# A change to a kernel

A Trainium2 kernel in raw Bass. Each change is traced through the code before it is run; then its result is given, and at the end why.

## The inputs

From the reference program:

~~~python
kernel_name = 'mk_sandwich_d2_jaxref_r4_3179f4'
~~~

The reference program's inputs, by name, type and shape:

~~~text
L0_attn_x: float32 [2, 1024, 1024]
L0_attn_Win: float32 [128, 1024]
L0_attn_bin: float32 [128]
L0_attn_ln1_w: float32 [4, 128]
L0_attn_ln1_b: float32 [4, 128]
L0_attn_phz_re: float32 [4, 128]
L0_attn_phz_im: float32 [4, 128]
L0_attn_lc_re: float32 [4, 128]
L0_attn_lc_im: float32 [4, 128]
L0_attn_sc_lin: float32 [4, 128]
L0_attn_ln2_w: float32 [4, 128]
L0_attn_ln2_b: float32 [4, 128]
L0_attn_W1: float32 [4, 512, 128]
L0_attn_b1: float32 [4, 512]
L0_attn_W2: float32 [4, 128, 512]
L0_attn_b2: float32 [4, 128]
L0_attn_lnl_w: float32 [128]
L0_attn_lnl_b: float32 [128]
L0_attn_Wout: float32 [1024, 128]
L0_attn_bout: float32 [1024]
L0_ffn_w1q: float32 [2752, 256]
L0_ffn_a1: float32 [2, 1024]
L0_ffn_b1: float32 [2752, 2]
L0_ffn_w3q: float32 [2752, 256]
L0_ffn_a3: float32 [2, 1024]
L0_ffn_b3: float32 [2752, 2]
L0_ffn_w2q: float32 [1024, 688]
L0_ffn_a2: float32 [2, 2752]
L0_ffn_b2: float32 [1024, 2]
L1_attn_Wq: float32 [1024, 1024]
L1_attn_Wkv: float32 [1024, 512]
L1_attn_Wo: float32 [1024, 1024]
L1_attn_bo: float32 [1024]
L1_ffn_W_org: float32 [1024, 1024]
L1_ffn_lora_down: float32 [8, 1024, 64]
L1_ffn_lora_up: float32 [8, 64, 1024]
L1_ffn_lora_keys: float32 [8, 128]
L1_ffn_Wq: float32 [128, 1024]
~~~

## The kernel

This version passes the check below. Parts that the changes do not touch are left out, as marked.

~~~python
from contextlib import ExitStack
import numpy as np
import concourse.bass as bass
from concourse import mybir
F32 = mybir.dt.float32
F32R = mybir.dt.float32r
ACT = mybir.ActivationFunctionType
ALU = mybir.AluOpType
AX = mybir.AxisListType.X
MUL, ADD, SUB = ALU.mult, ALU.add, ALU.subtract
NT = 16
D = 1024
# ... lines 13 to 21 left out
class Sig:
    def __init__(self, k, name, by=1, of=None, n=0):
        self.s = of.s if of else k.ctx.enter_context(k.nc.semaphore("s_" + name))
        self.by, self.n = by, n + (of.n if of else 0)
    def __call__(self, n):
        return self.s, (self.n + n) * self.by
# ... lines 28 to 39 left out
class K:
    def __init__(self, nc, ctx, io, out):
# ... lines 42 to 51 left out
        self.cst_in = Sig(self, "cst_in", 16)
        self.mh = Sig(self, "mh")
        self.mine = {e: Own(Sig(self, "own_" + e)) for e in ("act", "dve")}
        self.bar = Sig(self, "bar")
# ... lines 56 to 59 left out
        self.ldx = [Sig(self, f"ldx{i}", 16) for i in range(4)]
        self.stx = [Sig(self, f"stx{i}", 16) for i in range(4)]
        self.sty = [Sig(self, f"sty{i}", 16) for i in range(4)]
# ... lines 63 to 66 left out
    def sigs(self, pre, names):
        return [Sig(self, pre + n) for n in names.split()]
    def bank(self, b, n=1):
        return self.PS[:, 512 * b:512 * (b + n)]
# ... lines 71 to 166 left out
def load_bias(e, own, bias, ones, buf, loaded, sig):
# ... lines 168 to 174 left out
    e.tensor_tensor(bias[32:33, :], buf[32:33, :], bias[32:33, :].bitcast(F32), SUB).then_inc(sig.s, 1)
class StageA:
    def __init__(self, k, x_src, x_dst, xn_dst):
# ... lines 178 to 201 left out
        self.ldw = {n: Sig(k, "a_ld" + n, 16) for n in ("vec", "win", "rest", "bout")}
# ... lines 203 to 215 left out
    def plan(self):
# ... lines 217 to 220 left out
        for q in range(4):
            s = []
            for l in range(4):
# ... lines 224 to 229 left out
                for m in range(4):
                    s.append(("act", .65, "hid", 4 * l + m))
                    if m < 2:
                        s.append(("pe", .85, "up", 4 * l + m + 2))
                s += [("pe", 3.4, "down", l), ("dve", .6, "add", l)]
            steps.append(s + ln(8))
# ... lines 236 to 240 left out
        while any(at[q] < len(steps[q]) for q in range(4)):
# ... lines 242 to 254 left out
            self.order[e].append((name, q, i))
# ... lines 256 to 455 left out
    def dve(self, e):
# ... lines 457 to 463 left out
        e.tensor_tensor(self.win_l[:, :, :], self.xin[3][:, :].rearrange("p (c n) -> p c n", c=8),
                        self.win_h[:, :, :].bitcast(F32), SUB).then_inc(self.winl.s, 1)
        for i in range(NT + 2):
# ... lines 467 to 478 left out
            if i >= 2:
# ... lines 480 to 483 left out
                e.tensor_tensor(xl[:, :, cols], k.bank(2 * (t % 2), 2).rearrange("p (c n) -> p c n", c=8),
                                xh[:, :, cols].bitcast(F32), SUB).then_inc(self.xl.s, 1)
# ... lines 486 to 500 left out
    def phasors(self, e, own):
# ... lines 502 to 521 left out
        own(e.tensor_tensor(i1, t1, t2, SUB))
# ... lines 523 to 530 left out
    def dve_tab_all(self, e, own, level):
# ... lines 532 to 543 left out
        own(e.tensor_tensor(self.cosT[:, :, n:2 * n], T[2], T[0], SUB))
        own(e.tensor_tensor(self.sinT[:, :, n:2 * n], T[3], T[1], ADD))
        self.square(e, own, cn, sn)
    def square(self, e, own, cn, sn):
# ... lines 548 to 552 left out
        own(e.tensor_tensor(self.sm[:, 12, :], e2, e3, SUB))
# ... lines 554 to 558 left out
    def dve_tab(self, e, own, which):
# ... lines 560 to 564 left out
        for l in ls:
            own(e.scalar_tensor_tensor(out=self.cosT[:, l, n:2 * n], in0=self.cosT[:, l, 0:n], scalar=cn[:, l:l + 1],
                                       in1=self.tmp[:, l % 2, 0, 0:n], op0=MUL, op1=SUB))
# ... lines 568 to 639 left out
class StageB:
    def __init__(self, k, x_src, xn_src, x_dst, xn_dst):
# ... lines 642 to 666 left out
        self.ldn = [Sig(k, f"b_ldn{i}", 16) for i in range(2)]
        self.ldw = Sig(k, "b_ldw", 16)
        (self.zero_s, self.whi_s, self.wlo_s, self.tr_s, self.xt_s, self.fold_s, self.usb_s, self.xsum_s, self.xhi_s,
         self.xlo_s, self.low_s, self.lowc_s, self.lowd_s, self.up_s, self.silu_s, self.gate_s, self.g4_s, self.g1_s,
         self.ghi_s, self.glo_s, self.lora_s, self.u2c_s, self.sel2_s, self.s2hi_s, self.s2lo_s, self.down_s) = k.sigs(
            "b_", "zero whi wlo tr xt fold usb xsum xhi xlo low lowc lowd up silu gate g4 g1 ghi glo lora u2c sel2 "
# ... lines 673 to 959 left out
    def dve_piece(self, e, p):
# ... lines 961 to 964 left out
        e.tensor_tensor(lo, src, hi.bitcast(F32), SUB).then_inc(self.wlo_s.s, 1)
    def dve_prep(self, e, own, n, j):
        t, par = 2 * n + j // 3, n % 2
        if j == 6:
            o3 = self.k.bank(5).rearrange("p (v n) -> p v n", v=2)
            e.wait_ge(*self.lowc_s(n + 1))
            e.tensor_tensor(self.ux[64:96, par, :, :], o3[64:96], self.ur[64:96, :, :].bitcast(F32), SUB
                            ).then_inc(self.lowd_s.s, 1)
        elif j % 3 == 2:
# ... lines 974 to 986 left out
            e.tensor_tensor(self.xsl[:, par, :, cols], xs, self.xsh[:, par, :, cols].bitcast(F32), SUB
# ... lines 988 to 992 left out
    def dve_fold(self, e, n, r):
# ... lines 994 to 1005 left out
        e.tensor_tensor(self.gfl[0:rows, r, :], gf, self.gfh[0:rows, r, :].bitcast(F32), SUB).then_inc(self.glo_s.s, 1)
    def dve_s2(self, e, n):
        e.wait_ge(*self.s2hi_s(n + 1))
        e.tensor_tensor(self.gfl[64:96, 5, :], self.k.bank(5)[64:96, 0:256], self.gfh[64:96, 5, :].bitcast(F32), SUB
# ... lines 1010 to 1046 left out
                if s == 8 and n > 0:
                    T.dve_x_nm(e, 2 * n - 1)
                if 4 <= s <= 10 and n < 7:
                    self.dve_prep(e, own, n + 1, s - 4)
        self.dve_fold(e, 7, 5)
        self.dve_s2(e, 7)
        self.dve_down(e, own, 14, y)
        e.wait_ge(*self.down_s(16))
        T.dve_y(e, own, 15, y)
        T.dve_x(e, own, 14)
        T.dve_y_nm(e, 15)
        T.add(e, 15)
        T.dve_x_nm(e, 14)
        T.dve_x(e, own, 15)
        T.dve_x_nm(e, 15)
    def dve_down(self, e, own, t, y):
        T = self.tail
        e.wait_ge(*self.down_s(t + 1))
        T.dve_y(e, own, t, y)
        T.dve_y_nm(e, t)
        T.add(e, t)
    def pool(self, e):
        T = self.tail
        for t in range(NT):
            T.pool_y(e, t)
            if t < 14:
                T.pool_x(e, t)
        T.pool_x(e, 14)
        T.pool_x(e, 15)
ROUNDS = [(kt, max(128 * kt, 512 * half), 512 * half + 512) for half in range(2) for kt in range(4 * half + 4)]
MAXES = [(t, s, min(128 * t + 128, s + 512)) for t in range(8) for s in range(0, 128 * t + 128, 512)]
SCALE = float(1.0 / 32 ** 0.5)
SLOTS = [(r, g) for r in range(12) for g in range(4)]
HEADS = (0, 2, 4, 6, 1, 3, 5, 7)
LEAD = 12
def q_slots(first, step0, second, step1):
    return [first + step0 * n for n in range(8)] + [second + step1 * n for n in range(8)]
def q_job(o):
    return o, q_slots(48 * o - 112, 2, 48 * o - 94, 2), (48 * o - 95, 48 * o - 73)
JOBS = [("K0", None, None), ("K1", None, None), (0, None, None), (1, None, None), (2, None, None)]
JOBS += [q_job(3), q_job(4), q_job(5), (6, q_slots(172, 2, 188, 2), (194, 204)),
         ("K2", q_slots(208, 1, 217, 1), (217, 226)), (7, q_slots(230, 1, 239, 1), (241, 248)), q_job(8), q_job(9), q_job(10),
         ("K3", q_slots(405, 1, 414, 1), (414, 423)), (11, q_slots(427, 1, 436, 2), (436, 452)), q_job(12), q_job(13),
         q_job(14), q_job(15)]
JOB = {job[0]: n for n, job in enumerate(JOBS)}
RELOAD = [239 + 3 * n for n in range(8)] + [263 + 3 * n for n in range(8)]
class StageC:
    def __init__(self, k, xn_src):
        self.k, self.xn_src = k, xn_src
        nc = k.nc
        with ExitStack() as ctx:
            def sb(name, shape, dt=F32):
                return ctx.enter_context(nc.sbuf_tensor("c_" + name, shape, dt))
            self.xth, self.xtl = sb("xth", [128, 8, 1024], F32R), sb("xtl", [128, 8, 1024], F32R)
            self.K4, self.Q4 = sb("K4", [128, 8, 1024], F32R), sb("Q4", [128, 12, 1024], F32R)
            self.V = sb("V", [128, 8, 2, 8, 32])
            self.qh, self.ql = sb("qh", [128, 2, 512], F32R), sb("ql", [128, 512], F32R)
            self.wh, self.wl = sb("wh", [128, 8, 128], F32R), sb("wl", [128, 8, 128], F32R)
            self.mT = [sb(f"mT{i}", [32, 128], F32R) for i in range(2)]
            self.cH, self.cS = sb("cH", [128, 1024]), sb("cS", [128, 1024])
            self.raw = sb("raw", [128, 8, 128])
            with ExitStack() as early:
                self.x1l = early.enter_context(nc.sbuf_tensor("c_x1l", [128, 4, 1024], F32R))
                xin = [early.enter_context(nc.sbuf_tensor(f"c_xin{i}", [128, 1024], F32)) for i in range(2)]
                self.wh2, self.wl2 = (early.enter_context(nc.sbuf_tensor(f"c_w{i}2", [128, 8, 128], F32R)) for i in "hl")
            self.P, self.S = sb("P", [128, 3, 4, 512]), sb("S", [128, 4, 512])
        self.maskw = k.maskw
        self.mc = k.cmat[:, 0:64].rearrange("p (i g t) -> p i g t", i=2, g=4)
        self.rs = k.cmat[:, 64:80]
        self.xin = [xin[0][:, :], xin[1][:, :], self.cH[:, :], self.cS[:, :]]
        self.x1h, self.x1m = self.Q4[:, 0:8, :], self.Q4[:, 8:12, :]
        self.raws = {1: self.V[:, 6:8, :, :, :].rearrange("p a b g d -> p (a b g d)").rearrange("p (c n) -> p c n", c=8)}
        self.wvh = [self.K4[:, 4 * q, :].rearrange("p (c n) -> p c n", c=4) for q in range(2)]
        self.wvl = [self.K4[:, 4 * q + 2, :].rearrange("p (c n) -> p c n", c=4) for q in range(2)]
        self.x1_d = nc.dram_tensor("x1_d", (2, 128, 8, 1024), F32, kind="Internal").ap()
        (self.given_s, self.xtr_s, self.xhi_s, self.xlo_s, self.vmm_s, self.vcp_s, self.qmm_s, self.qhi_s, self.qlo_s,
         self.whi_s, self.wlo_s, self.amax_s, self.mx_s, self.mtr_s, self.mtc_s, self.score_s, self.exp_s, self.diag_s,
         self.psum_s, self.pv_s, self.sum_s, self.evv_s, self.evs_s, self.rec_s, self.mul_s) = k.sigs(
            "c_", "given xtr xhi xlo vmm vcp qmm qhi qlo whi wlo amax mx mtr mtc score exp diag psum pv sum evv evs rec mul")
        self.x0 = [k.used["x"][i] + k.extra[i] for i in range(4)]
        for i in range(4):
            k.extra[i] += 4
        self.wld = [Sig(k, f"c_wld{i}", 16) for i in range(2)]
        self.placed = [Sig(k, f"c_placed{g}", 16) for g in range(4)]
        self.k4 = Sig(k, "c_k4", 16)
        self.mrow = [Sig(k, f"c_mrow{i}", 16) for i in range(2)]
        self.den, self.ctx = [Sig(k, f"c_den{i}", 16) for i in range(2)], [Sig(k, f"c_ctx{i}", 16) for i in range(2)]
        self.x1st, self.x1ld = Sig(k, "c_x1st", 16), [Sig(k, f"c_x1ld{i}", 16) for i in range(2)]
        self.tables()
    def tables(self):
        self.step_at, self.evac_at, self.place_at, self.split_at = {}, {}, {}, {}
        for n, (what, slots, place) in enumerate(JOBS):
            if slots:
                for q, S in enumerate(slots):
                    self.step_at[S] = (n, q)
                self.evac_at[slots[7] + 1], self.evac_at[slots[15] + 1] = (n, 0), (n, 1)
                self.place_at[place[0]], self.place_at[place[1]] = (n, 0), (n, 1)
                self.split_at[slots[15] + 2] = n + 1
        turns = [(0, a) for a in range(48)] + [(0, 48)] + [(1, a) for a in range(LEAD)]
        for o in range(16):
            for s in range(48):
                A = 48 * o + s + 48 + LEAD
                if A < 768:
# ... lines 1150 to 1157 stand in the diff
    def turn_bank(self, o, a):
        return self.k.bank((3, 4, 6)[self.turn[o, a] % 3])
    def ldx(self, i, n):
        s = self.k.ldx[i]
        return s(self.x0[i] + n)
    def weight(self, n):
        io = self.k.io
        if n < 2:
            return io["wv"][:, 128 * n:128 * n + 128]
        what = JOBS[n - 1][0]
        if n == 2 or what in ("K2", "K3"):
            b = 0 if n == 2 else 1
            return io["wk"][:, 128 * b:128 * b + 128]
        j = HEADS[what % 8]
        return io["wq"][:, 128 * j:128 * j + 128]
    @staticmethod
    def piece_of(n):
        return 2 if n < 2 else n + 1
    @staticmethod
    def job_bank(n, part):
# ... lines 1178 to 1183 stand in the diff
            return [self.k4(24 * int(what[1]) + 12 * part + 12)]
        return [self.placed[g](6 * what + 3 * part + 3) for g in range(4)]
    @staticmethod
    def adds(o, r):
        return 10 * o + (max(r, 1) if r < 4 else max(r, 5) - 1)
    def sp_w(self, e, n):
        if n < len(JOBS) + 1:
            if n > 1:
                e.wait_ge(*self.wlo_s(1 if n == 2 else n))
            e.dma_start(self.raws.get(n, self.raw[:, :, :]), self.weight(n).rearrange("(c p) n -> p c n", p=128)).then_inc(self.wld[n % 2].s, 16)
    def sp_x(self, e, u):
        t = (u + 8) % 16
        if u >= 4:
            e.wait_ge(*self.xtr_s(u - 3))
        e.dma_start(self.xin[u % 4], self.xn_src[128 * t:128 * t + 128, :]).then_inc(self.k.ldx[u % 4].s, 16)
    def sp_place(self, e, n, part):
        what = JOBS[n][0]
        c = slice(512 * part, 512 * part + 512)
        e.wait_ge(*self.qlo_s(2 * n + part + 1))
        if what in ("K0", "K1", "K2", "K3"):
            first = (1, 0, 0, 1)[int(what[1])]
            if what == "K1":
                e.wait_ge(*self.given_s(3))
            elif what != "K0":
                e.wait_ge(*self.score_s(192 if what == "K2" else 384))
# ... lines 1209 to 1215 stand in the diff
        if o == 0:
            e.wait_ge(*self.x1st(16))
        if o >= 3:
            e.wait_ge(*self.score_s(48 * (o - 2)))
# ... lines 1220 to 1226 stand in the diff
        if o >= 3:
            e.wait_ge(*self.score_s(48 * (o - 2)))
        q = 4 * (o % 3)
        e.dma_start(self.Q4[96:97, q:q + 4, :].bitcast(F32).rearrange("a q (t n) -> a (q t) n", n=128),
                    self.mT[o % 2][:, :].bitcast(F32)).then_inc(self.mrow[o % 2].s, 16)
    def sp_finish(self, e, E, step):
        k, den, c = self.k, self.den[E % 2], slice(512 * (E % 2), 512 * (E % 2) + 512)
        sums, recs = k.sum_d[4 * E:4 * E + 4, :], k.rec_d[4 * E:4 * E + 4, :]
        n = 7 * (E // 2)
        if step == 0:
            e.wait_ge(*self.evs_s(E + 1))
            e.dma_start(sums, self.cS[0:128:32, c]).then_inc(den.s, 16)
        elif step == 1:
            e.wait_ge(*den(n + 1))
            if E > 0:
                e.wait_ge(*self.den[1 - E % 2](7 * ((E - 1) // 2) + 3))
            e.dma_start(self.rs[:, :], sums.rearrange("a (x y) -> (a x) y", y=16)).then_inc(den.s, 16)
        elif step == 2:
            e.wait_ge(*self.rec_s(E + 1))
            e.dma_start(recs.rearrange("a (x y) -> (a x) y", y=16), self.rs[:, :]).then_inc(den.s, 16)
        elif step == 3:
            e.wait_ge(*den(n + 3))
            for q in range(4):
                e.dma_start(self.cS[32 * q:32 * q + 32, c], recs[q, :].partition_broadcast(32)).then_inc(den.s, 16)
        else:
            b, j = E // 16, HEADS[E % 16 // 2]
# ... lines 1253 to 1259 stand in the diff
    def sp(self, e):
        self.sp_x(e, 0)
        self.sp_w(e, 0)
        self.sp_w(e, 1)
        for u in range(1, 4):
            self.sp_x(e, u)
        self.sp_w(e, 2)
        for u in range(4, 16):
            self.sp_x(e, u)
            if u == 11:
                self.sp_w(e, 3)
            if u >= 14:
                self.sp_place(e, 0, u - 14)
        self.sp_w(e, 4)
        for part in range(2):
            self.sp_place(e, 1, part)
        for n in (2, 3):
            for part in range(2):
                self.sp_place(e, n, part)
            self.sp_w(e, n + 3)
        self.sp_place(e, 4, 0)
        self.sp_mrow(e, 0)
        self.sp_place(e, 4, 1)
        self.sp_w(e, 7)
        for o in range(16):
            for s in range(48):
                S = 48 * o + s
                for step in range(5):
                    E = self.finish_at(S, step)
                    if E is not None:
                        self.sp_finish(e, E, step)
                if S in self.place_at:
                    self.sp_place(e, *self.place_at[S])
                if S in self.split_at:
                    self.sp_w(e, self.split_at[S] + 2)
                if s == 40 and o < 15:
                    self.sp_mrow(e, o + 1)
        self.sp_finish(e, 30, 4)
        for step in range(5):
            self.sp_finish(e, 31, step)
        for i in range(2):
            e.wait_ge(*self.ctx[i](16))
    def pe_x(self, e, u):
        k, bk = self.k, 2 * (u % 2)
        e.wait_ge(*self.ldx(u % 4, u // 4 + 1))
        if u >= 2:
            e.wait_ge(*self.xlo_s(u - 1))
        for c in range(8):
            m = e.transpose(k.PS[:, 512 * bk + 128 * c:512 * bk + 128 * c + 128], self.xin[u % 4][:, 128 * c:128 * c + 128],
                            k.ident)
        m.then_inc(self.xtr_s.s, 1)
    def x_of(self, early, c, cols):
        if early:
            return self.x1h[:, c, cols], (self.x1m if c < 4 else self.x1l)[:, c % 4, cols]
        return self.xth[:, c, cols], self.xtl[:, c, cols]
    def pe_v(self, e, u):
        o = self.k.bank(4 + u % 2)[:, 0:256]
        cols = slice(128 * (u % 8), 128 * (u % 8) + 128)
        e.wait_ge(*self.xlo_s(u + 1))
        if u == 0:
            e.wait_ge(*self.wlo_s(2))
        if u >= 2:
            e.wait_ge(*self.vcp_s(u - 1))
        for c in range(8):
            h, l = self.x_of(u < 8, c, cols)
            wh, wl = self.wvh[c // 4][:, c % 4, :], self.wvl[c // 4][:, c % 4, :]
            e.matmul(o, h, wh, start=c == 0, stop=False)
            e.matmul(o, h, wl, start=False, stop=False)
            m = e.matmul(o, l, wh, start=False, stop=c == 7)
        m.then_inc(self.vmm_s.s, 1)
    def pe_job(self, e, n, q):
        what, slots, _ = JOBS[n]
        part, c = q // 8, q % 8
        if c == 0:
            if part == 0:
                e.wait_ge(*self.wlo_s(self.piece_of(n) + 1))
            if what == 8:
                e.wait_ge(*self.x1ld[part](8))
            if slots:
                e.wait_ge(*self.qlo_s(2 * n + part))
            elif n > 0:
                e.wait_ge(*self.qlo_s(2 * n + part - 1))
            if n == 1 and part == 0:
                e.wait_ge(*self.vcp_s(16))
        cols = slice(512 * part, 512 * part + 512)
        o = self.k.bank(self.job_bank(n, part))
        h, l = self.x_of(what == "K0", c, cols)
        wh, wl = self.w(self.piece_of(n))
        e.matmul(o, wh[:, c, :], h, start=c == 0, stop=False)
        e.matmul(o, wh[:, c, :], l, start=False, stop=False)
        m = e.matmul(o, wl[:, c, :], h, start=False, stop=c == 7)
        if c == 7:
            m.then_inc(self.qmm_s.s, 1)
    def pe_turn(self, e, o, a):
        n = self.turn[o, a]
        if n >= 3:
            o2, a2 = self.turns[n - 3]
            if a2 >= 49:
                e.wait_ge(*self.evs_s(2 * o2 + (1 if a2 == 49 else 0)))
            else:
                e.wait_ge(*(self.mtc_s(o2 + 1) if a2 == 48 else self.mx_s(48 * o2 + a2 + 1)))
        return self.turn_bank(o, a)
    def pe_amax(self, e, o, a):
        g, (t, lo, hi) = a // 12, MAXES[a % 12]
        if a % 12 == 0:
            e.wait_ge(*self.placed[g](6 * (o + 1)))
        if a == 0 and o in (0, 8, 12):
            e.wait_ge(*self.k4({0: 48, 8: 72, 12: 96}[o]))
        bank = self.pe_turn(e, o, a)
        e.matmul(bank[:, 0:hi - lo], self.Q4[0:96, 4 * (o % 3) + g, 128 * t:128 * t + 128],
                 self.K4[0:96, HEADS[o % 8], lo:hi], start=True, stop=True).then_inc(self.amax_s.s, 1)
    def pe_mrow(self, e, o):
        e.wait_ge(*self.mx_s(48 * o + 48))
        bank = self.pe_turn(e, o, 48)
        e.transpose(bank[0:32, 0:128], self.mc[:, o % 2, :, :].rearrange("p g t -> p (g t)"), self.k.ident
                    ).then_inc(self.mtr_s.s, 1)
    def pe_score(self, e, o, r, g):
        kt, lo, hi = ROUNDS[r]
        i = 48 * o + 4 * r + g
        if r == 0 and g == 0:
            e.wait_ge(*self.mrow[o % 2](o // 2 + 1))
        if i >= 3:
            e.wait_ge(*self.exp_s(i - 2))
        e.matmul(self.k.bank(i % 3)[:, 0:hi - lo], self.K4[0:97, HEADS[o % 8], 128 * kt:128 * kt + 128],
                 self.Q4[0:97, 4 * (o % 3) + g, lo:hi], start=True, stop=True).then_inc(self.score_s.s, 1)
    def pe_pv(self, e, o, r):
        k, (kt, lo, hi) = self.k, ROUNDS[r]
        half = lo // 512
        E = 2 * o + half
        e.wait_ge(*self.exp_s(48 * o + 4 * r + 4))
        if lo == 128 * kt:
            e.wait_ge(*self.diag_s(8 * o + kt + 1))
        if kt == 0 and E > 0:
            e.wait_ge(*self.evv_s(E))
        P = self.P[:, (12 * o + r) % 3, :, :]
        for g in range(4):
            m = e.matmul(k.bank(5)[32 * g:32 * g + 32, lo - 512 * half:512], self.V[:, kt, o // 8, HEADS[o % 8], :],
                         P[:, g, 0:hi - lo], start=kt == 0, stop=kt == 4 * half + 3, skip_group_check=True)
        m.then_inc(self.pv_s.s, 1)
    @staticmethod
    def sum_turn(E):
        return (E // 2, 49) if E % 2 == 0 else (E // 2 + 1, 50)
    def pe_sum(self, e, E):
        k = self.k
        e.wait_ge(*self.psum_s(self.adds(E // 2, (3, 11)[E % 2])))
        bank = self.pe_turn(e, *self.sum_turn(E))
        for g in range(4):
            m = e.matmul(bank[32 * g:32 * g + 32, :], k.ones[:, 0:32], self.S[:, g, :], start=True, stop=True,
                         skip_group_check=True)
        m.then_inc(self.sum_s.s, 1)
    def pe(self, e):
        for u in range(18):
            if u < 16:
                self.pe_x(e, u)
            if u > 1:
                self.pe_v(e, u - 2)
            if u in (10, 11):
                for q in range(8):
                    self.pe_job(e, 0, 8 * (u - 10) + q)
        for n in (1, 2):
            for q in range(16):
                self.pe_job(e, n, q)
        ahead = [(0, a) for a in range(48)] + [(1, a) for a in range(LEAD)]
        for q in range(32):
            self.pe_job(e, 3 + q // 16, q % 16)
            for o, a in ahead[max(0, 5 * (q - 8) // 2):max(0, 5 * (q - 7) // 2)]:
                self.pe_amax(e, o, a)
                if a == 47:
                    self.pe_mrow(e, 0)
        for o in range(16):
            for s, (r, g) in enumerate(SLOTS):
                S = 48 * o + s
                self.pe_score(e, o, r, g)
                A = S + 48 + LEAD
                if A < 768:
                    self.pe_amax(e, A // 48, A % 48)
                if s == 38 and o < 15:
# ... lines 1437 to 1448 stand in the diff
        if n < len(JOBS) + 1:
            e.wait_ge(*self.wld[n % 2](n // 2 + 1))
            if n < 2:
                raw = self.raws.get(n, self.raw[:, :, :])
                for q in range(2):
                    m = e.copy(self.wvh[q][:, :, 128 * n:128 * n + 128], raw[:, 4 * q:4 * q + 4, :])
                m.then_inc(self.whi_s.s, 1)
                return
            if n >= 4:
                e.wait_ge(*self.qmm_s(2 * n - 4 if n < 7 else 2 * n - 2))
            e.copy(self.w(n)[0][:, :, :], self.raw[:, :, :]).then_inc(self.whi_s.s, 1)
    def act_x(self, e, u):
        cols = slice(128 * (u % 8), 128 * (u % 8) + 128)
        e.wait_ge(*self.xtr_s(u + 1))
        e.copy((self.x1h if u < 8 else self.xth)[:, :, cols], self.k.bank(2 * (u % 2), 2).rearrange("p (c n) -> p c n", c=8)
               ).then_inc(self.xhi_s.s, 1)
    def act_v(self, e, u):
        e.wait_ge(*self.vmm_s(u + 1))
        src = self.k.bank(4 + u % 2)[:, 0:256]
        e.copy(self.V[:, u % 8, :, (u // 8 + 1) % 2:8:2, :], src.rearrange("p (b g d) -> p b g d", b=2, g=4)
               ).then_inc(self.vcp_s.s, 1)
    def act_job(self, e, n, part):
        e.wait_ge(*self.qmm_s(2 * n + part + 1))
        if n > 0:
            for w in self.done(n - 1, part):
                e.wait_ge(*w)
        e.copy(self.qh[:, part, :], self.k.bank(self.job_bank(n, part))).then_inc(self.qhi_s.s, 1)
    def act_mrow(self, e, o):
        e.wait_ge(*self.mtr_s(o + 1))
        if o >= 2:
            e.wait_ge(*self.mrow[o % 2](o // 2))
        e.copy(self.mT[o % 2][:, :], self.turn_bank(o, 48)[0:32, 0:128]).then_inc(self.mtc_s.s, 1)
    def act_x1(self, e, n):
        part, q, low = n // 8, n // 2 % 4, n % 2
        c = slice(512 * part, 512 * part + 512)
        e.wait_ge(*self.xlo_s(4 * part + 4))
        x = (self.x1m if q < 2 else self.x1l)[:, 2 * q % 4:2 * q % 4 + 2, c] if low else self.x1h[:, 2 * q:2 * q + 2, c]
        e.dma_start(self.x1_d[low, :, 2 * q:2 * q + 2, c], x.bitcast(F32)).then_inc(self.x1st.s, 16)
    def act_reload(self, e, n):
        part, q, low = n // 8, n // 2 % 4, n % 2
        c = slice(512 * part, 512 * part + 512)
        e.wait_ge(*self.qmm_s(2 * JOB[7] + part + 1))
        e.dma_start((self.xtl if low else self.xth)[:, 2 * q:2 * q + 2, c].bitcast(F32), self.x1_d[low, :, 2 * q:2 * q + 2, c]
                    ).then_inc(self.x1ld[part].s, 16)
    def act_exp(self, e, o, r, g):
        kt, lo, hi = ROUNDS[r]
        i, R = 48 * o + 4 * r + g, 12 * o + r
        e.wait_ge(*self.score_s(i + 1))
        if g == 0 and R >= 3:
            e.wait_ge(*self.pv_s(R - 2))
            e.wait_ge(*self.psum_s(self.adds(*divmod(R - 3, 12))))
        e.activation(self.P[:, R % 3, g, 0:hi - lo], self.k.bank(i % 3)[:, 0:hi - lo], ACT.Exp, scale=SCALE).then_inc(self.exp_s.s, 1)
    def act_evac(self, e, E, sums):
        c = slice(512 * (E % 2), 512 * (E % 2) + 512)
        if sums:
            e.wait_ge(*self.sum_s(E + 1))
            if E >= 2:
                e.wait_ge(*self.mul_s(E - 1))
            e.copy(self.cS[:, c], self.turn_bank(*self.sum_turn(E))).then_inc(self.evs_s.s, 1)
            return
        e.wait_ge(*self.pv_s(12 * (E // 2) + (4, 12)[E % 2]))
        if E >= 2:
            e.wait_ge(*self.ctx[E % 2](E // 2))
        e.copy(self.cH[:, c], self.k.bank(5)).then_inc(self.evv_s.s, 1)
    def act(self, e):
        for u in range(19):
            if u < 16:
                self.act_x(e, u)
            if u == 0:
                self.act_w(e, 0)
                self.act_w(e, 1)
            if u in (6, 12):
                self.act_w(e, 2 if u == 6 else 3)
            if u >= 3:
                self.act_v(e, u - 3)
            if u in (12, 13):
                self.act_job(e, 0, u - 12)
            if 6 <= u < 14:
                self.act_x1(e, 2 * u - 12)
                self.act_x1(e, 2 * u - 11)
        for n in range(1, 5):
            for part in range(2):
                self.act_job(e, n, part)
                if n == 4 and part == 0:
                    self.act_mrow(e, 0)
            if n < 4:
                self.act_w(e, n + 3)
# ... lines 1536 to 1550 stand in the diff
                    self.act_w(e, self.split_at[S] + 1)
                if S in RELOAD:
                    self.act_reload(e, RELOAD.index(S))
                if s == 39 and o < 15:
                    self.act_mrow(e, o + 1)
        for sums in range(2):
            self.act_evac(e, 31, sums)
    def dve_w(self, e, n):
        if n < len(JOBS) + 1:
            e.wait_ge(*self.whi_s(n + 1))
            if n < 2:
                c = slice(128 * n, 128 * n + 128)
                raw = self.raws.get(n, self.raw[:, :, :])
                for q in range(2):
                    m = e.tensor_tensor(self.wvl[q][:, :, c], raw[:, 4 * q:4 * q + 4, :], self.wvh[q][:, :, c].bitcast(F32), SUB)
                m.then_inc(self.wlo_s.s, 1)
                return
            wh, wl = self.w(n)
            e.tensor_tensor(wl[:, :, :], self.raw[:, :, :], wh[:, :, :].bitcast(F32), SUB).then_inc(self.wlo_s.s, 1)
    def dve_x(self, e, u):
        cols = slice(128 * (u % 8), 128 * (u % 8) + 128)
        src = self.k.bank(2 * (u % 2), 2).rearrange("p (c n) -> p c n", c=8)
        e.wait_ge(*self.xhi_s(u + 1))
        if u < 8:
            e.tensor_tensor(self.x1m[:, :, cols], src[:, 0:4, :], self.x1h[:, 0:4, cols].bitcast(F32), SUB)
            e.tensor_tensor(self.x1l[:, :, cols], src[:, 4:8, :], self.x1h[:, 4:8, cols].bitcast(F32), SUB).then_inc(self.xlo_s.s, 1)
        else:
# ... lines 1578 to 1587 stand in the diff
        n = hi - lo
        m, r = self.mc[:, o % 2, g, t:t + 1], self.turn_bank(o, a)[:, 0:n]
        e.wait_ge(*self.amax_s(48 * o + a + 1))
        if a == 0 and o >= 2:
            e.wait_ge(*self.mtr_s(o - 1))
        if hi < 128 * t + 128:
            e.tensor_reduce(m, r, AX, ALU.max).then_inc(self.mx_s.s, 1)
            return
        if lo > 0:
            e.wait_ge(*self.mx_s(48 * o + a))
        e.tensor_tensor_reduce(out=r, in0=r, in1=self.maskw[:, 512 - n:512], scale=1.0, scalar=m if lo > 0 else -3.0e38,
                               op0=ADD, op1=ALU.max, accum_out=m).then_inc(self.mx_s.s, 1)
    def dve_rec(self, e, E):
        e.wait_ge(*self.den[E % 2](7 * (E // 2) + 2))
        e.reciprocal(self.rs[:, :], self.rs[:, :]).then_inc(self.rec_s.s, 1)
    def dve(self, e):
        k = self.k
        for u in range(16):
            self.dve_x(e, u)
            if u == 0:
                self.dve_w(e, 0)
                self.dve_w(e, 1)
                e.memset(self.maskw[:, 0:384], 0.0).then_inc(self.given_s.s, 1)
            if u in (6, 12):
                self.dve_w(e, 2 if u == 6 else 3)
            if u in (12, 13):
                self.dve_job(e, 0, u - 12)
        e.wait_ge(*self.vmm_s(16))
        e.memset(self.K4[96:97, 0:8:2, :].bitcast(F32), -1.0).then_inc(self.given_s.s, 1)
        e.memset(self.K4[96:97, 1:8:2, :].bitcast(F32), -1.0).then_inc(self.given_s.s, 1)
        e.wait_ge(*self.given_s(3))
        for n in (1, 2):
            for part in range(2):
                self.dve_job(e, n, part)
            self.dve_w(e, n + 3)
        ahead = [(0, a) for a in range(48)] + [(1, a) for a in range(LEAD)]
        for q in range(32):
            for o, a in ahead[max(0, 5 * (q - 8) // 2):max(0, 5 * (q - 7) // 2)]:
                self.dve_amax(e, o, a)
            if q % 8 == 7:
                self.dve_job(e, 3 + q // 16, q % 16 // 8)
            if q == 15:
                self.dve_w(e, 6)
        for o in range(16):
            for s in range(48):
                S = 48 * o + s
                A = S + 48 + LEAD
                if A < 768:
                    self.dve_amax(e, A // 48, A % 48)
                if S in self.evac_at:
                    self.dve_job(e, *self.evac_at[S])
                if S in self.split_at:
                    self.dve_w(e, self.split_at[S] + 1)
                E = self.finish_at(S, 2)
                if E is not None:
                    self.dve_rec(e, E)
        self.dve_rec(e, 31)
    def pool_mul(self, e, E):
        c = slice(512 * (E % 2), 512 * (E % 2) + 512)
        e.wait_ge(*self.den[E % 2](7 * (E // 2) + 7))
        e.tensor_tensor(self.cH[:, c], self.cH[:, c], self.cS[:, c], MUL).then_inc(self.mul_s.s, 1)
    def pool(self, e):
        S, adds = self.S, 0
        for o in range(16):
            for r, (kt, lo, hi) in enumerate(ROUNDS):
                P, E = self.P[:, (12 * o + r) % 3, :, :], 2 * o + r // 4 - r // 8
                n, at = hi - lo, lo - 512 * (lo // 512)
                e.wait_ge(*self.exp_s(48 * o + 4 * r + 4))
                if lo == 128 * kt:
                    e.affine_select(out=P[:, :, 0:128], in_=P[:, :, 0:128], compare_op=ALU.is_ge, fill=0.0, base=0,
                                    pattern=[[0, 4], [1, 128]], channel_multiplier=-1).then_inc(self.diag_s.s, 1)
                if kt == 0:
                    continue
                if r == 8 and o > 0:
                    self.pool_mul(e, 2 * o - 1)
                if r == 11:
                    self.pool_mul(e, 2 * o)
                before = S
                if kt == 1:
                    before = self.P[:, (12 * o + r - 1) % 3, :, :]
# ... lines 1668 to 1673 left out
                elif at > 0:
                    e.tensor_copy(S[:, :, 0:at], before[:, :, 0:at])
                e.tensor_tensor(S[:, :, at:512], before[:, :, at:512], P[:, :, 0:n], ADD).then_inc(self.psum_s.s, 1)
                adds += 1
        self.pool_mul(e, 31)
class StageO:
    def __init__(self, k, x_src, x_dst, xn_dst):
# ... lines 1681 to 1695 left out
        self.ldw = [Sig(k, f"o_ldw{i}", 16) for i in range(4)]
        self.ldi = [Sig(k, f"o_ldi{i}", 16) for i in range(3)]
        self.ldb, k.ldd = Sig(k, "o_ldb", 16), Sig(k, "o_ldd", 16)
# ... lines 1699 to 1781 left out
    def dve(self, e):
# ... lines 1783 to 1785 left out
        for c in range(8):
            e.wait_ge(*self.whi(c + 1))
            e.tensor_tensor(self.wl[:, c, :], self.stg[c][:, :], self.wh[:, c, :].bitcast(F32), SUB).then_inc(self.wlo.s, 1)
        for i in range(1, NT + 6):
# ... lines 1790 to 1799 left out
            if i - 1 < NT:
# ... lines 1801 to 1803 left out
                e.tensor_tensor(l[:, :, :], self.inr[t % 3][:, :].rearrange("p (c n) -> p c n", c=8), h[:, :, :].bitcast(F32), SUB
# ... lines 1805 to 1811 left out
class StageD:
    def __init__(self, k, old, x_src, xn_src, x_dst):
        self.k, self.xn_src = k, xn_src
        nc = k.nc
        with ExitStack() as ctx:
# ... lines 1817 to 1826 left out
            self.xT.append((sb("h1", [128, 8, 128], F32R), sb("l1", [128, 8, 128], F32R)))
        self.wos = [self.wo, self.yr[0], self.yr[1]]
        self.ldo = [Sig(k, "d_ldo", 16, old.ldw[i], 2) for i in range(3)]
        self.ldi = [Sig(k, "d_ldi", 16, old.ldi[i], (6, 5)[i]) for i in range(2)]
        (self.cd, self.cp, self.ca, self.ups, self.eff, self.sum, self.tr) = k.sigs(
            "d_", "cd cp ca ups eff sum tr")
        self.whi, self.wlo = Sig(k, "d_whi", 1, old.whi, 8), Sig(k, "d_wlo", 1, old.wlo, 8)
        self.xhi, self.xlo, self.out = (Sig(k, "d_out", 1, s, NT) for s in (old.xhi, old.xlo, old.out))
# ... lines 1835 to 1983 left out
    def dve_chunk(self, e, c):
# ... lines 1985 to 1991 left out
        e.tensor_tensor(l[:, c % 8, :], wo, h[:, c % 8, :].bitcast(F32), SUB).then_inc(self.wlo.s, 1)
    def dve(self, e):
# ... lines 1994 to 2005 left out
        for i in range(1, NT + 4):
# ... lines 2007 to 2014 left out
            if i - 1 < NT:
# ... lines 2016 to 2018 left out
                e.tensor_tensor(l[:, :, :], k.bank(0, 2).rearrange("p (c n) -> p c n", c=8), h[:, :, :].bitcast(F32), SUB
# ... lines 2020 to 2023 left out
def program(nc, io, out):
    with ExitStack() as ctx:
# ... lines 2026 to 2028 left out
        stages.append(StageD(k, stages[3], s[4], s[5], out))
# ... lines 2030 to 2124 left out
~~~

## The check

Each version is built for the chip and then run in the instruction-level simulator with its race detector on. The run must end, and the outputs must be finite and agree with the reference within bounds. A version can fail by a data race, a semaphore race, a deadlock, NaN or inf, wrong values, a read of memory that it has not written, or a refusal by the build. The simulator fills memory that was never written with NaN and refuses most reads of bytes that still belong to an earlier tile. The race detector takes semaphore waits and drains, with what follows from them, as order. Queue order serves between TensorE's matmuls and transposes, except in the row-tile case below; on another engine it does not order a compute instruction's write after an earlier compute instruction's read, whatever the distance. It also counts as data races, when nothing orders them, two engines on one PSUM bank and 32-partition quadrant, reads included; two matmuls from different row tiles of one tiling mode into one bank and quadrant; and two Pool instructions in which different Q7 cores both read or both write the same 16 partitions, the cores being counted from each operand's start partition. A wait on an engine's compute instruction covers its earlier compute instructions. Most reads of SBUF or PSUM bytes last written under another tensor's name are refused, padding included.

## Change 1, to the kernel above

~~~diff
--- before.py
+++ after.py
@@ -1150,8 +1150,8 @@
                     turns.append((A // 48, A % 48))
                 if s == 38 and o < 15:
                     turns.append((o + 1, 48))
-                if s == 7 and o > 0 or s == 23:
-                    turns.append((o, 49 if s == 23 else 50))
+                if s == 9 and o > 0 or s == 25:
+                    turns.append((o, 49 if s == 25 else 50))
         turns.append((16, 50))
         self.turn = {t: n for n, t in enumerate(turns)}
         self.turns = turns
@@ -1178,6 +1178,8 @@
         return 7 if JOBS[n][1] else 5 + 2 * part if n else 6 + part
     def w(self, n):
         return (self.wh2, self.wl2) if n in (3, 5) else (self.wh, self.wl)
+    def low(self, n, part):
+        return self.cH[:, 512:1024].bitcast(F32R) if 1 <= n < 5 and part else self.ql[:, :]
     def done(self, n, part):
         what = JOBS[n][0]
         if what in ("K0", "K1", "K2", "K3"):
@@ -1209,7 +1211,7 @@
                 e.wait_ge(*self.amax_s(192 if what == "K2" else 384))
             for g in range(4):
                 j, s = 2 * g + first, slice(32 * g, 32 * g + 32)
-                for r, q in ((0, self.qh[s, part, :]), (32, self.qh[s, part, :]), (64, self.ql[s, :])):
+                for r, q in ((0, self.qh[s, part, :]), (32, self.qh[s, part, :]), (64, self.low(n, part)[s, :])):
                     e.dma_start(self.K4[r:r + 32, j, c].bitcast(F32), q.bitcast(F32)).then_inc(self.k4.s, 16)
             return
         o = what
@@ -1220,7 +1222,7 @@
             e.wait_ge(*self.amax_s(48 * (o - 2)))
         for g in range(4):
             q, s = 4 * (o % 3) + g, slice(32 * g, 32 * g + 32)
-            for r, x in ((0, self.qh[s, part, :]), (32, self.ql[s, :]), (64, self.qh[s, part, :])):
+            for r, x in ((0, self.qh[s, part, :]), (32, self.low(n, part)[s, :]), (64, self.qh[s, part, :])):
                 e.dma_start(self.Q4[r:r + 32, q, c].bitcast(F32), x.bitcast(F32)).then_inc(self.placed[g].s, 16)
     def sp_mrow(self, e, o):
         e.wait_ge(*self.mtc_s(o + 1))
@@ -1253,7 +1255,7 @@
             e.wait_ge(*self.mul_s(E + 1))
             e.dma_start(k.ctxT[128 * j:128 * j + 128, 1024 * b + c.start:1024 * b + c.stop], self.cH[:, c]
                         ).then_inc(self.ctx[E % 2].s, 16)
-    FINISH = (10, 13, 17, 20, 35)
+    FINISH = (11, 14, 18, 21, 37)
     def finish_at(self, S, step):
         o, s = divmod(S - self.FINISH[step], 48)
         return 2 * o - 1 if s == 0 and o > 0 else 2 * o if s == 16 and o >= 0 else None
@@ -1437,12 +1439,13 @@
                     self.pe_mrow(e, o + 1)
                 if S in self.step_at:
                     self.pe_job(e, *self.step_at[S])
-                if g == 3 and S > 3:
-                    self.pe_pv(e, *divmod(S // 4 - 1, 12))
-                if s == 7 and o > 0:
+                if g == 1 and S > 8:
+                    self.pe_pv(e, *divmod(S // 4 - 2, 12))
+                if s == 9 and o > 0:
                     self.pe_sum(e, 2 * o - 1)
-                if s == 23:
+                if s == 25:
                     self.pe_sum(e, 2 * o)
+        self.pe_pv(e, 15, 10)
         self.pe_pv(e, 15, 11)
         self.pe_sum(e, 31)
     def act_w(self, e, n):
@@ -1536,15 +1539,15 @@
         for o in range(16):
             for s, (r, g) in enumerate(SLOTS):
                 S = 48 * o + s
+                if s == 10 and o > 0:
+                    self.act_evac(e, 2 * o - 1, 1)
+                if s == 26:
+                    self.act_evac(e, 2 * o, 1)
                 self.act_exp(e, o, r, g)
-                if s == 4 and o > 0:
+                if s == 6 and o > 0:
                     self.act_evac(e, 2 * o - 1, 0)
-                if s == 9 and o > 0:
-                    self.act_evac(e, 2 * o - 1, 1)
-                if s == 20:
+                if s == 22:
                     self.act_evac(e, 2 * o, 0)
-                if s == 25:
-                    self.act_evac(e, 2 * o, 1)
                 if S in self.evac_at:
                     self.act_job(e, *self.evac_at[S])
                 if S in self.split_at:
@@ -1578,10 +1581,12 @@
             e.tensor_tensor(self.xtl[:, :, cols], src, self.xth[:, :, cols].bitcast(F32), SUB).then_inc(self.xlo_s.s, 1)
     def dve_job(self, e, n, part):
         e.wait_ge(*self.qhi_s(2 * n + part + 1))
-        if n + part > 0:
-            for w in self.done(n - 1 + part, 1 - part):
+        before = [(0, 0)] if (n, part) == (0, 1) else [(0, 1)] if (n, part) == (1, 0) else \
+            [(n - 1, part)] if 2 <= n < 5 or (n, part) == (5, 0) else [(n - 1 + part, 1 - part)] if n >= 5 else []
+        for m in before:
+            for w in self.done(*m):
                 e.wait_ge(*w)
-        e.tensor_tensor(self.ql[:, :], self.k.bank(self.job_bank(n, part)), self.qh[:, part, :].bitcast(F32), SUB
+        e.tensor_tensor(self.low(n, part), self.k.bank(self.job_bank(n, part)), self.qh[:, part, :].bitcast(F32), SUB
                         ).then_inc(self.qlo_s.s, 1)
     def dve_amax(self, e, o, a):
         g, (t, lo, hi) = a // 12, MAXES[a % 12]
~~~

### Trace

1. The diff, hunk by hunk.
- `tables`: the sum turns move from s == 7/23 to s == 9/25; this changes the rotation over banks 3, 4, 6.
- New `low(n, part)`: `cH[:, 512:1024]` as F32R for n = 1..4 with part 1, otherwise `ql`.
- `sp_place`: the K4 and Q4 DMAs read `low(n, part)`; semaphores `k4` and `placed[g]`.
- `FINISH`: each step is 1 to 2 slots later.
- `pe`: `pe_pv` runs one round later, at g == 1; the sums run at s = 9/25; round 10 of head 15 joins the tail.
- `act`: the sum evacuations run before the exp at s = 10/26, the value evacuations after the exp at s = 6/22.
- `dve_job`: new `before` list; the output is `low(n, part)`.

2. Turns. In `tables` each slot appends amax, then mrow at 38, then the sum. `pe` issues amax, mrow, job, pv and sum in that order. Both now use s = 9 and 25, so `self.turn` matches the issue order. The last sum stays (16, 50). This closes.

3. PV rounds. At S = 9, `divmod(9 // 4 - 2, 12)` is (0, 0). At S = 53 it is (0, 11), and at S = 765 (765 // 4 = 191) it is round 189 = (15, 9). The tail adds (15, 10) and (15, 11), so all 192 rounds are issued once. `act_exp` for R waits for pv(R - 2), which is round R - 3. At S = 12 (R = 3) it needs round 0, issued at S = 9. PE runs ahead only to `exp_s(i - 2)`: the score at S = 9 needs exp 7, which ACT issues freely. No cycle here.

4. Sums and evacuations. `pe_sum(0)` at S = 25 needs `psum_s(adds(0, 3))` = 3, the add of round 3. That add needs exp 16, and no later PE work. The ACT evacuation comes before exp 26 and waits for sum 1. PE reaches S = 25 needing only exp 23 for its score, so neither side waits on the other. A bank holding a sum turn is reused three turns later, at about S = 28, whose wait on `evs_s` is met before exp 26. The value evacuation for E = 0 at S = 22 needs pv(4): round 3 is issued at S = 21. PE's next kt = 0 round, r = 4, is at S = 25 and waits for evv(1), issued after exp 22; the score at 25 needs exp 23. This closes.

5. Legality of `low`. It is an SBUF view [128, 512], written by `tensor_tensor` with one PSUM input and one SBUF input, as `ql` was. The name `c_cH` is unchanged, and every byte read by the place DMAs is written first by `dve_job`, with `qlo_s(2 * n + part + 1)` between them. The earlier holder is `xin[2]`, last read by transpose u = 14. `dve_job(1, 1)` waits for qhi(4), ACT before it for qmm(4), and that matmul follows the transpose on PE. This closes.

6. Reuse of `ql` and `cH` under the `before` list. (0, 1) waits for (0, 0); (1, 0) waits for (0, 1); (1, 1) waits for nothing; (2, 0) waits for (1, 0); (2, 1) waits for (1, 1); likewise to (4, 1); (5, 0) waits for (4, 0); (5, 1) for (5, 0). As a list of buffers this names the right previous owner each time. The question is whether each wait still proves what it names.

7. The counts. `done(1, 0)` is `k4(24 * 1 + 12 * 0 + 12)` = 36 DMAs, or 576, and `done(1, 1)` is 48. Both parts increment the same `k4`. Formerly `dve_job(1, 1)` waited for `done(1, 0)`, so part 1's DMAs could not start until `k4` reached 36. Now its list is empty. Does another wait hold part 1 back?
- `act_job(1, 1)` waits for qmm(4) and `done(0, 1)` = k4(24).
- `dve_job(1, 1)` waits only for qhi(4).
- `sp_place(1, 1)` waits for qlo(4) and given(3), which was met long before.
None needs k4(36). K1's 12 DMAs of part 0 and 12 of part 1 can be in flight together on one semaphore.

8. What then waits at the middle value: `act_job(2, 0)` and `dve_job(2, 0)` both wait for `k4(36)`. With k4 at 24 after K0, part 1's increments can supply some of the 12 while a part 0 DMA is unfinished. Could the SP queue order repair it? The Trainium skill's DMA page states that completion is not FIFO per issuing engine, and warns that two DMAs in flight on one semaphore let a wait pass before the earlier one has landed. The order is not given.

9. The same shape follows in jobs 2 to 4. `dve_job(2, 1)` waits for `done(1, 1)`, not for `done(2, 0)`. So `placed[g]` takes three increments of part 0 and three of part 1 together, while `act_job(3, 0)` and `dve_job(3, 0)` wait for `placed[g](3)`. Jobs 3 and 4 repeat it at 9 and 15. With `k4(36)` the consequence is that `qh` or `ql` may be overwritten while a part 0 DMA still reads it.

10. The other end of `cH`. `act_evac(1, 0)` writes `cH[:, 512:1024]` at S = 54 after pv(12). The DMAs of (4, 1) read those columns and finish at `placed[g](18)`. PE waits for 18 at amax (2, 12g): S = 36, 48, 60, 72 for g = 0..3. PE issued pv(12) at S = 53, so by these waits only g = 0 and 1 are covered. `act_job(5, 0)` at S = 47 waits for 15; `act_job(5, 1)`, which waits for 18, comes at S = 65. For g = 2 and 3 no wait on `placed` covers the read: a possible second fault, a data race, later in the run.

11. FINISH. The evacuation at s = 10 precedes step 0 at s = 11, and ctx step 4 for odd E (s = 37) precedes its next evacuation at s = 6. Issue order holds.

12. Weighing. The wait for k4(36) during K1 is met first, and exists on every schedule because nothing orders part 1's increments after it. The `cH` write at S = 54 comes after. The forecast is a semaphore race on `k4`, then on `placed[g]`, with the data race on `cH` as the alternative report.

Verdict before the run: it fails with a semaphore race (chance of passing: 7 in 100).

### Result

The version failed with a semaphore race.

~~~text
SemaphoreRace: Activation (I-16746) waits for semaphore $222 s_c_k4 >= 576, which can be met by SP (I-480) (incremented it to 400), SP (I-481) (incremented it to 416), SP (I-482) (incremented it to 432), SP (I-483) (incremented it to 448), SP (I-484) (incremented it to 464), SP (I-485) (incremented it to 480), SP (I-486) (incremented it to 496), SP (I-487) (incremented it to 512), SP (I-488) (incremented it to 528), SP (I-489) (incremented it to 544), SP (I-490) (incremented it to 560), SP (I-491) (incremented it to 576) and also by SP (I-484) (incremented it to 464), SP (I-485) (incremented it to 480), SP (I-486) (incremented it to 496), SP (I-487) (incremented it to 512), SP (I-488) (incremented it to 528), SP (I-489) (incremented it to 544), SP (I-490) (incremented it to 560), SP (I-491) (incremented it to 576), SP (I-494) (incremented it to 592), SP (I-495) (incremented it to 608), S
~~~

## Trying a fix

Steps 7 to 9 already found this. ACT's wait `s_c_k4 >= 576` is `done(1, 0)`, or k4(36). I-480 to I-491 are 12 increments up to 576, and SP's I-494, reaching 592, may replace one; the message is cut there. The empty `before` list of `(1, 1)` set it off; the fix also adds waits for the batches on `placed[g]` and for step 10's `cH`.

~~~diff
--- before.py
+++ after.py
@@ -1203,4 +1203,7 @@
         c = slice(512 * part, 512 * part + 512)
         e.wait_ge(*self.qlo_s(2 * n + part + 1))
+        if n + part > 0:
+            for w in self.done(n - 1 + part, 1 - part):
+                e.wait_ge(*w)
         if what in ("K0", "K1", "K2", "K3"):
             first = (1, 0, 0, 1)[int(what[1])]
@@ -1513,4 +1516,7 @@
         if E >= 2:
             e.wait_ge(*self.ctx[E % 2](E // 2))
+        if E == 1:
+            for w in self.done(4, 1):
+                e.wait_ge(*w)
         e.copy(self.cH[:, c], self.k.bank(5)).then_inc(self.evv_s.s, 1)
     def act(self, e):
~~~

SP now issues each placement only after the previous one has landed, so every later increment follows those that a wait counted; DVE still fills its second buffer early. SP waits only for its own issued DMAs, so no cycle appears. The wait before evacuation 1 covers all four groups that read `cH`, and `(5, 0)` cannot add to its counts early. No semaphore is added. The remaining risk is an ordering that the removed DVE waits used to supply, or the shifted turns. Chance of passing: 83 in 100.

The patched version passed the check.

The pass confirms that nothing more is reported on `k4`, `placed` or `cH`; the patched version was not run on a chip. No run tested the `act_evac` hunk alone. The first hunk cures the race. For part 1 of job 0, part 0 of job 1, and from `(5, 1)` on, its wait adds no order, since `dve_job` already waited for the same counts. It gives more order than this race needs at `(2, 0)`, whose DMAs increment `placed` while those of `(1, 1)` increment `k4`. Given up is the overlap of neighbouring placements in jobs 1 to 5; DVE still fills its second buffer early.

## Why change 1 failed

The rule is on the Trainium skill's DMA page: two DMAs in flight on one semaphore can let a wait pass before the earlier has landed. An increment that the wait did not count is safe when ordered after the wait or after the increments that it counted. Before the change, `dve_job` waited for `self.done(n - 1 + part, 1 - part)`, and so held each batch back until the one before had landed. A chip could overwrite `qh` during a DMA's read (not run).

The trace in hindsight. Steps 7 and 8 decided it, and they hold.

Step 9's batches on `placed` were not named by the message. The patched version orders those batches too, and the `(4, 1)` to `(5, 0)` handover, where `dve_job(5, 0)` waits only for `done(4, 0)`.

Step 10's suspected race was never reported, and no run had the first hunk without the wait in `act_evac`. SP's own wait for `done(4, 1)` holds back SP, not ACT.

To carry over. When a change gives a second buffer to work that a single buffer had serialised, recheck each semaphore the two DMA batches share: a wait for a middle count is sound when the later batch's increments are ordered after that wait or after the earlier batch's landing.
